# A change to a kernel

A Trainium2 kernel in raw Bass. Each change is traced through the code before it is run; then its result is given, and at the end why.

## The inputs

From the reference program:

~~~python
kernel_name = 'mk_adaln_d1_jaxref_r4_516c7d'
~~~

The reference program's inputs, by name, type and shape:

~~~text
L0_attn_x: float32 [2, 1024, 512]
L0_attn_W_K: float32 [16, 128, 512]
L0_attn_W_Q: float32 [16, 128, 512]
L0_attn_W_V: float32 [16, 128, 512]
L0_attn_W_O: float32 [512, 2048]
L0_ffn_Wg: float32 [512, 8]
L0_ffn_bg: float32 [8]
L0_ffn_Wgate: float32 [6, 512, 256]
L0_ffn_bgate: float32 [6, 256]
L0_ffn_Wup: float32 [6, 512, 256]
L0_ffn_bup: float32 [6, 256]
L0_ffn_Wdown: float32 [6, 256, 512]
L0_ffn_bdown: float32 [6, 512]
L0_ffn_Ws_up: float32 [512, 512]
L0_ffn_bs_up: float32 [512]
L0_ffn_Ws_down: float32 [512, 512]
L0_ffn_bs_down: float32 [512]
L0_c: float32 [2, 512]
L0_wmod: float32 [512, 3072]
~~~

## The kernel

This version passes the check below. Parts that the changes do not touch are left out, as marked.

~~~python
from contextlib import ExitStack
import concourse.bass as bass
from concourse import mybir
F32 = mybir.dt.float32
F32R = mybir.dt.float32r
ACT = mybir.ActivationFunctionType
ALU = mybir.AluOpType
AX = mybir.AxisListType
P = 128
EPS = 1e-5
MASKED = -1e10
def block_kernel(nc, x_in, w_attn, w_mod, c_T, w_router, b_router, w_routed, w_shared_up, w_shared_down,
                 b_shared_up, b_down, out):
    B, S, D = x_in.shape
    H = w_attn.shape[0]
    DC = D // P
    QT = S // P
    NT = B * QT
    W = 512
    NG = S // W
    TG = B * NG
    TPG = W // P
    E = b_router.shape[0]
    NR = w_routed.shape[0]
    NSH = w_shared_down.shape[0]
    NM = NSH + NR
    HC = w_shared_down.shape[2] // D
    HID = HC * P
    SCALE = float(P) ** -0.5
    TOPK = NR
    y_dram = nc.dram_tensor("y_scratch", (B, S, D), F32, kind="Internal").ap()
    x2_dram = nc.dram_tensor("x2_scratch", (B, S, D), F32, kind="Internal").ap()
    def tiles(dram, group):
        b, g = divmod(group, NG)
        return dram[b, g * W:(g + 1) * W, :].rearrange("(t p) d -> p t d", p=P)
# ... lines 36 to 38 left out
    with ExitStack() as ctx:
        def sb(name, shape, dt, c=ctx):
            return c.enter_context(nc.sbuf_tensor(name, shape, dt))
        def sem(name):
            return ctx.enter_context(nc.semaphore(name))
        ident = sb("ident", [P, P], F32)
# ... lines 45 to 50 left out
        sc = sb("sc", [P, DC, B], F32)
        sc_wide = sb("sc_wide", [P, DC * B, P], F32)
        NLN = 2 * TG
        st = sb("st", [P, NLN, TPG, 6], F32)
# ... lines 55 to 125 stand in the diff
        mix = sb("mix", [P, NT, 1 + NR], F32)
        rank = sb("rank", [P, NT, E], F32)
        gs = sb("gs", [P, NT, E], F32)
# ... lines 129 to 134 left out
        ps_s = [ps(f"ps_s{k}", [P, 2, W]) for k in range(2)]
        ps_t = [ps(f"ps_t{k}", [P, W]) for k in range(2)]
# ... lines 137 to 142 stand in the diff
        WO_BANK = [0, 1, 0, 1, 1, 0, 0, 1]
        P_BANK = [0, 1, 0, 1, 0, 1, 0, 1, 1, 0, 0, 1]
        def score_pieces(i):
            return (1, P * (i + 1)) if P * (i + 1) <= W else (2, P * (i + 1) // 2)
# ... lines 147 to 150 left out
        ps_gu = [[ps_s[c][:, k, :] for k in range(2)] for c in range(2)]
        ps_d = [ps_t[0], ps_t[1], ps_g[0], ps_g[1]]
# ... lines 153 to 156 left out
        wmod_loaded = [sem(f"wmod_loaded{v}") for v in range(6)]
# ... lines 158 to 164 left out
        x_loaded = [sem(f"x_loaded{g}") for g in range(NG)]
# ... lines 166 to 169 left out
        ln_rstd = sem("ln_rstd")
        xn_ready = sem("xn_ready")
# ... lines 172 to 177 stand in the diff
        wqkv_rounded = sem("wqkv_rounded")
        wqkv_split = sem("wqkv_split")
        wo_rounded = sem("wo_rounded")
        wo_split = sem("wo_split")
        proj_done = sem("proj_done")
        qk_hi_done = sem("qk_hi_done")
        qk_lo_done = sem("qk_lo_done")
        vT_copied = sem("vT_copied")
        vtr_done = sem("vtr_done")
# ... lines 187 to 195 left out
        pv_done = sem("pv_done")
# ... lines 197 to 199 left out
        wo_done = sem("wo_done")
        acc_done = sem("acc_done")
# ... lines 202 to 209 stand in the diff
        wr_rounded = sem("wr_rounded")
        wr_split = sem("wr_split")
# ... lines 212 to 216 left out
        bd_step = sem("bd_step")
# ... lines 218 to 226 left out
        mixT_done = sem("mixT_done")
        mixT_read = sem("mixT_read")
        bias_done = sem("bias_done")
        bias_added = sem("bias_added")
# ... lines 231 to 237 left out
        F_added = sem("F_added")
# ... lines 239 to 242 left out
        UNITS = H
        ATT = B * UNITS
        @block.sync
        def _(sp):
            sp.dma_start(cT[:, :, :], c_T).then_inc(cT_loaded, 16)
            mod_v = w_mod.rearrange("(k p) n -> p k n", p=P)
            def load_mod(v, dst):
                sp.dma_start(dst, mod_v[:, :, v * D:(v + 1) * D]).then_inc(wmod_loaded[v], 16)
            def load_x(b):
                for g in range(NG):
                    sp.dma_start(x_sb[:, g], tiles(x_in, NG * b + g)).then_inc(x_loaded[g], 16)
# ... lines 254 to 260 left out
            def stream(U, head_qkv, head_wo, par):
                if head_qkv is not None:
                    sp.wait_ge(wqkv_split, 3 * U + 6)
                    load_qkv(head_qkv, 1 - par)
# ... lines 265 to 273 stand in the diff
            load_mod(2, wmod[:, 2])
            sp.wait_ge(wqkv_split, 3)
            load_qkv(2, 0)
            for b in range(B):
# ... lines 278 to 281 left out
                more = b + 1 < B
                stream(u0 + UNITS - 4, UNITS - 1, UNITS - 2, 0)
                stream(u0 + UNITS - 3, 0 if more else None, UNITS - 1, 1)
                if more:
                    stream(u0 + UNITS - 2, 1, 0, 0)
                    sp.wait_ge(score_done, QT * (u0 + UNITS - 1))
                    load_x(b + 1)
# ... lines 289 to 306 stand in the diff
            load_shared(0)
# ... lines 308 to 324 stand in the diff
            sp.wait_ge(gd_split, NSH)
# ... lines 326 to 345 left out
        def _(pool):
# ... lines 347 to 359 left out
            nc.gpsimd.affine_select(out=rest_rows[:, :], in_=rest_rows[:, :], compare_op=ALU.is_ge, fill=0.0,
                                    base=-NB, pattern=[[-1, 1]], channel_multiplier=1).then_inc(const_done, 1)
            pool.wait_ge(const_done, 4)
            nc.gpsimd.affine_select(out=rest_rows[:, :], in_=rest_rows[:, :], compare_op=ALU.is_ge, fill=0.0,
                                    base=2 * NB - 1, pattern=[[-1, 1]], channel_multiplier=-1) \
# ... lines 365 to 375 stand in the diff
                    nc.gpsimd.tensor_tensor(wqkv_lo[:, k], wqkv_raw[:, par, k], wqkv_hi[:, k].bitcast(F32),
                                            ALU.subtract).then_inc(wqkv_split, 1)
            def split_wo(unit, par, loads, first=False):
                pool.wait_ge(wo_loaded[par], 16 * loads)
# ... lines 380 to 385 left out
            half = UNITS // 2
            for b in range(B):
                u0 = b * UNITS
                if b == 0:
                    split_qkv(0, 0, 1, first=True)
# ... lines 391 to 397 stand in the diff
                    split_wo(u0 + 1 + 2 * it, 1, b * half + it + 1)
                    split_qkv(u0 + 3 + 2 * it, 1, b * half + it + 2)
                    split_wo(u0 + 2 + 2 * it, 0, b * half + it + 2)
# ... lines 401 to 407 stand in the diff
                                    ALU.subtract).then_inc(wr_split, 1)
            def split_slice(m, par):
                pool.wait_ge(wf_loaded, 32 * m + 32)
                hi, lo = w_gd[par]
                round_to(hi[:, :, :], wf_raw[:, 0:2]).then_inc(gd_rounded, 1)
                pool.wait_ge(gd_rounded, m + 1)
                nc.gpsimd.tensor_tensor(lo[:, :, :], wf_raw[:, 0:2], hi[:, :, :].bitcast(F32), ALU.subtract) \
                  .then_inc(gd_split, 1)
            def split_up(n, par):
                hi, lo = w_up[par]
                round_to(hi[:, :, :], wf_raw[:, 2:3]).then_inc(up_rounded, 1)
                round_to(bgu[par][:, :, :], bgu_raw).then_inc(bgu_ready, 1)
                pool.wait_ge(up_rounded, n + 1)
# ... lines 421 to 428 stand in the diff
                for par in range(2):
                    m = 2 * it + par + NSH
                    pool.wait_ge(down_done, NT * (m - 1))
# ... lines 432 to 434 left out
        def _(act):
            nc_act = nc.scalar
            act.wait_ge(cT_loaded, 16)
            nc_act.activation(sc[:, :, :], cT[:, :, :], ACT.Exp, scale=-1.0).then_inc(silu_exp, 1)
            def layer_norm_sd(G):
                act.wait_ge(ln_var, G + 1)
                nc_act.activation(sd[:, G], sd[:, G], ACT.Sqrt).then_inc(ln_sd, 1)
            def layer_norm_out(G, dst_hi, col, banks, vec, b, chunks=range(DC)):
                for dc in chunks:
                    act.wait_ge(lnT_done, DC * G + dc + 1)
# ... lines 445 to 454 stand in the diff
                    dst = (q_hi, k_hi)[k // 2][par]
                    nc_act.activation(dst[:, g * W:(g + 1) * W], bank, ACT.Copy,
                                      scale=SCALE if k < 2 else 1.0).then_inc(qk_hi_done, 1)
                else:
                    nc_act.activation(vT[:, g, :], bank, ACT.Copy).then_inc(vT_copied, 1)
# ... lines 460 to 478 left out
            def slot(U, par, has_prev=True, has_next=True, also=lambda i: None):
# ... lines 480 to 504 left out
                if has_next:
# ... lines 506 to 511 stand in the diff
            def next_sd(b):
# ... lines 513 to 532 stand in the diff
                with act.Fori(0, UNITS // 2 - 1) as it:
# ... lines 534 to 546 left out
            def hidden_hi(step, tg, shared=False):
                for c in range(HC):
                    if shared:
                        act.wait_ge(silu_done, HC * step + c + 1)
                    else:
# ... lines 552 to 561 stand in the diff
                        normalise(tg + 1, range(DC // HC * c, DC // HC * (c + 1)))
                    silu(tg, c, lambda c: bsu[:, 0, c:c + 1], first=(tg == 0))
                hidden_hi(tg, tg, shared=True)
                if tg + 2 < TG:
                    layer_norm_sd(TG + tg + 2)
# ... lines 567 to 579 stand in the diff
                    n = 2 * it + par
# ... lines 581 to 586 left out
        def _(dve):
# ... lines 588 to 599 left out
            def layer_norm_stats(G, src):
                for t in range(TPG):
                    v.bn_stats(st[:, G, t], src[:, t]).then_inc(ln_stat, 1)
                for t in range(TPG):
                    dve.wait_ge(ln_stat, TPG * G + t + 1)
# ... lines 605 to 620 stand in the diff
                dve.wait_ge(mod_done, count)
                mod_ps = bank[:, 0:4 * DC * B].rearrange("p (v b) -> p v b", b=B)
                for vec in vecs:
                    rows = slice(vec * DC, (vec + 1) * DC)
                    last = v.tensor_scalar_add(mod_cols[:, rows], mod_ps[:, rows], float(vec % 2))
                last.then_inc(mod_read, 1)
            def gate_row(n, dst, bank, count):
# ... lines 628 to 630 left out
                v.tensor_scalar_add(dst, dst, -1.0).then_inc(gate_step, 1)
                dve.wait_ge(gate_step, 3 * n + 2)
                v.tensor_tensor(bank, bank, dst, ALU.mult).then_inc(gate_step, 1)
# ... lines 634 to 643 stand in the diff
                                       scalar=SCALE if k < 2 else 1.0, in1=hi[par][:, cols].bitcast(F32),
                                       op0=ALU.mult, op1=ALU.subtract).then_inc(qk_lo_done, 1)
            def v_rest(unit, par, g, bank):
# ... lines 647 to 650 left out
            def row_max(unit, i):
                pieces, n = score_pieces(i)
                bank = ps_s[i % 2]
                at = P * i - (pieces - 1) * n
# ... lines 655 to 679 left out
            def slot(U, par, has_prev=True, has_next=True, also=lambda i: None):
# ... lines 681 to 719 left out
                if has_next:
                    v_rest(U + 1, 1 - par, 1, ps_t[1])
                    row_max(U + 1, 0)
# ... lines 723 to 734 stand in the diff
                        if i in (1, 2):
# ... lines 736 to 749 stand in the diff
                if b == 0:
# ... lines 751 to 759 stand in the diff
                if b > 0:
                    last = QT * u0 - QT
# ... lines 762 to 769 stand in the diff
                    for n in range(B):
                        gate_row(n, ga_row[:, n], ps_g[n % 2][:, :], 2 + n)
# ... lines 772 to 777 left out
                slot(u0 + UNITS - 1, 1, has_next=False, also=ahead(b))
                if b + 1 < B:
                    layer_norm_rest(NG * (b + 1), hT_hi, hT_lo, 0, LN_BANKS[0])
# ... lines 781 to 792 stand in the diff
                    for c in range(HC):
                        dve.wait_ge(up_done, HC * step - HC * TG * NSH + c + 1)
                        dve.wait_ge(silu_done, HC * step + c + 1)
# ... lines 796 to 803 left out
            def add_down(m, tg, col=None):
                for k in range(TPG):
                    t = TPG * tg + k
                    dve.wait_ge(down_done, NT * m + t + 1)
                    if col is None:
                        if m == 0:
                            v.tensor_copy(F[:, t], ps_d[k][:, :]).then_inc(F_added, 1)
                        else:
                            dve.wait_ge(F_added, NT * (m - 1) + t + 1)
                            v.tensor_tensor(F[:, t], F[:, t], ps_d[k][:, :], ALU.add).then_inc(F_added, 1)
                    else:
                        dve.wait_ge(F_added, NT * m - NT + t + 1)
                        v.scalar_tensor_tensor(out=F[:, t], in0=ps_d[k][:, :],
# ... lines 817 to 823 stand in the diff
                v.scalar_tensor_tensor(out=bd_raw[:, :], in0=bd[:, :].bitcast(F32), scalar=rest_rows[0:3 * NB, :],
                                       in1=bd_raw[:, :], op0=ALU.mult, op1=ALU.add).then_inc(bd_step, 1)
                dve.wait_ge(bd_step, 2)
                v.tensor_copy(bd[:, :], bd_raw[:, :]).then_inc(bd_step, 1)
            def route():
# ... lines 829 to 863 left out
                v.tensor_tensor(mix[:, :, 1:1 + NR], rank[:, :, 0:NR], ginv[:, :, None].to_broadcast([P, NT, NR]),
                                ALU.mult).then_inc(mix_ready, 1)
                dve.wait_ge(mix_ready, 2)
                for part in range(2):
                    v.tensor_copy(mix3[:, :, part * NB:(part + 1) * NB], mix[:, :, :]).then_inc(mix3_step, 1)
# ... lines 869 to 908 stand in the diff
                    dve.wait_ge(F_added, NT * (NM - 1) + t + 1)
                    v.tensor_tensor(F[:, t], F[:, t], gb_row[:, tg // NG], ALU.mult).then_inc(F_scaled, 1)
# ... lines 911 to 913 left out
            def expert(n, m, par, last=False):
                for tg in range(TG):
# ... lines 916 to 918 left out
                    else:
# ... lines 920 to 925 stand in the diff
                    dve.wait_ge(bgu_ready, n + 1)
                    expert(n, NSH + n, par)
# ... lines 928 to 934 left out
        def _(pe):
            mm = nc.tensor.matmul
# ... lines 937 to 942 left out
            order = [0, 1, 3, 4]
            def mod_columns(n, w, bank):
                mod_ps = bank[:, 0:4 * DC * B].rearrange("p (v b) -> p v b", b=B)
                pe.wait_ge(wmod_loaded[order[n]], 16)
                for dc in range(DC):
                    for k in range(DC):
                        last = mm(mod_ps[:, n * DC + dc, :], w[:, k, dc * P:(dc + 1) * P],
                                  sc[:, k, :], start=(k == 0), stop=(k == DC - 1))
                return last
# ... lines 952 to 1029 left out
            def slot(U, par, has_prev=True, has_next=True, also=None):
# ... lines 1031 to 1150 left out
                p_transpose(U, 7, p_used)
                if has_next:
# ... lines 1153 to 1159 stand in the diff
                def used(dc):
                    if g == 0:
# ... lines 1162 to 1175 left out
            for b in range(B):
                u0 = b * UNITS
                if b == 0:
                    normalised_T(0, 0)
# ... lines 1180 to 1188 stand in the diff
                scores(u0, 0, 0)
                scores(u0, 0, 1)
# ... lines 1191 to 1214 left out
            def gate_chunk(step, par, tg, c, shared=False, first=False):
                for k in range(1 if shared else 2):
                    if not first:
                        pe.wait_ge((silu_done, hid_lo_done)[k], HC * step - HC + c + 1)
                    hi, lo = (w_gd, w_up)[k][par]
                    for dc in range(DC):
                        at = dc * HID + c * P
# ... lines 1222 to 1225 left out
            def gates_up(step, m, par, tg, shared=False):
                if tg == 0:
                    pe.wait_ge(gd_split, m + 1)
                    if not shared:
# ... lines 1230 to 1236 stand in the diff
                        pe.wait_ge(gateT_ready, tg + 2 if tg + 1 < TG else TG)
                    if isinstance(m, int) and m == 0 and tg == TG - 1 and k == 0:
                        pe.wait_ge(route_step, 1)
                    if isinstance(m, int) and m == 0 and tg == 0:
                        if k == 0:
                            pe.wait_ge(gateT_ready, 1)
                            pe.wait_ge(mod_read, 2 + 2 * B)
                    else:
                        pe.wait_ge(F_added, NT * m + TPG * (tg - 1) + k + 1)
# ... lines 1246 to 1252 stand in the diff
                    if tg == 0:
                        if dc == 0:
# ... lines 1255 to 1288 left out
            pe.wait_ge(F_added, NT - 2 * TPG + 1)
            gate_T = gateT[:, :, :].rearrange("e g w -> e (g w)")
            for t in range(NT):
# ... lines 1292 to 1320 stand in the diff
                    for tg in range(TG):
# ... lines 1322 to 1327 left out
def kernel(**inputs):
# ... lines 1329 to 1332 left out
    H, Dh, D = a["attn_W_Q"].shape
    DC = D // P
    NR, _, HID = a["ffn_Wgate"].shape
    HC = HID // P
    NSH = a["ffn_Ws_up"].shape[1] // HID
# ... lines 1338 to 1366 left out
~~~

## The check

Each version is built for the chip and then run in the instruction-level simulator with its race detector on. The run must end, and the outputs must be finite and agree with the reference within bounds. A version can fail by a data race, a semaphore race, a deadlock, NaN or inf, wrong values, a read of memory that it has not written, or a refusal by the build. The simulator fills memory that was never written with NaN and refuses most reads of bytes that still belong to an earlier tile. The race detector takes semaphore waits and drains, with what follows from them, as order. Queue order serves between TensorE's matmuls and transposes, except in the row-tile case below; on another engine it does not order a compute instruction's write after an earlier compute instruction's read, whatever the distance. It also counts as data races, when nothing orders them, two engines on one PSUM bank and 32-partition quadrant, reads included; two matmuls from different row tiles of one tiling mode into one bank and quadrant; and two Pool instructions in which different Q7 cores both read or both write the same 16 partitions, the cores being counted from each operand's start partition. A wait on an engine's compute instruction covers its earlier compute instructions. Most reads of SBUF or PSUM bytes last written under another tensor's name are refused, padding included.

## Change 1, to the kernel above

~~~diff
--- before.py
+++ after.py
@@ -55,71 +55,73 @@
         mv = sb("mv", [P, NLN, TPG, 2], F32)
         sd = sb("sd", [P, NLN, TPG], F32)
         rstd = sb("rstd", [P, NLN, TPG], F32)
+        w_gd = [None, None]
+        with ExitStack() as y:
+            acc = sb("acc", [P, QT, D], F32, y)
+        w_gd[1] = [sb(f"w_gd_{part}1", [P, 2, HC * D], F32R) for part in ("hi", "lo")]
         attn = ExitStack()
         hT_hi = sb("hT_hi", [P, DC, S], F32R, attn)
         hT_lo = sb("hT_lo", [P, DC, S], F32R, attn)
-        q_hi, q_lo, k_hi, k_lo = [], [], [], []
-        for par in range(2):
-            if par == 0:
-                with ExitStack() as ln:
-                    x_sb = sb("x_sb", [P, NG, TPG, D], F32, ln)
-            q_hi.append(sb(f"q_hi{par}", [P, S], F32R, attn))
-            q_lo.append(sb(f"q_lo{par}", [P, S], F32R, attn))
-            k_hi.append(sb(f"k_hi{par}", [P, S], F32R, attn))
-            k_lo.append(sb(f"k_lo{par}", [P, S], F32R, attn))
-        v_hi = [sb(f"v_hi{par}", [P, QT, P], F32R, attn) for par in range(2)]
-        v_lo = [sb(f"v_lo{par}", [P, QT, P], F32R, attn) for par in range(2)]
+        with ExitStack() as ln:
+            x_sb = sb("x_sb", [P, NG, TPG, D], F32, ln)
+        def qk(par):
+            return [sb(f"{name}{par}", [P, S], F32R, attn) for name in ("q_hi", "q_lo", "k_hi", "k_lo")]
+        def values_sb(par):
+            return [sb(f"{name}{par}", [P, QT, P], F32R, attn) for name in ("v_hi", "v_lo")]
+        qk_even = qk(0)
         vT = sb("vT", [P, NG, W], F32, attn)
         wqkv_raw = sb("wqkv_raw", [P, 2, 3, DC, P], F32, attn)
-        wo_raw = sb("wo_raw", [P, 2, D], F32, attn)
         wqkv_hi = sb("wqkv_hi", [P, 3, DC, P], F32R, attn)
         wqkv_lo = sb("wqkv_lo", [P, 3, DC, P], F32R, attn)
+        v_even = values_sb(0)
+        q_hi, q_lo, k_hi, k_lo = zip(qk_even, qk(1))
+        v_hi, v_lo = zip(v_even, values_sb(1))
+        wo_raw = sb("wo_raw", [P, 2, D], F32, attn)
         wo_hi = sb("wo_hi", [P, D], F32R, attn)
         wo_lo = sb("wo_lo", [P, D], F32R, attn)
         probs = sb("probs", [P, 2, S], F32, attn)
         z_hi = sb("z_hi", [P, S], F32R, attn)
         z_lo = sb("z_lo", [P, S], F32R, attn)
-        acc = sb("acc", [P, QT, D], F32, attn)
+        with ExitStack() as mod:
+            wmod = sb("wmod", [P, 3, DC, D], F32, mod)
+            mod_rows = sb("mod_rows", [B, 2, D], F32, mod)
+        pT_hi = [sb(f"pT_hi{g}", [P, 4 * (g + 1), W], F32R, attn) for g in range(NG)]
+        pT_lo = [sb(f"pT_lo{g}", [P, 4 * (g + 1), W], F32R, attn) for g in range(NG)]
         ga_row = sb("ga_row", [P, B, D], F32, attn)
         nmax = sb("nmax", [P, QT], F32, attn)
         rsum = sb("rsum", [P, 2, QT], F32, attn)
         rinv = sb("rinv", [P, 2, QT], F32, attn)
-        with ExitStack() as mod:
-            wmod = sb("wmod", [P, 3, DC, D], F32, mod)
-        pT_hi = [sb(f"pT_hi{g}", [P, 4 * (g + 1), W], F32R, attn) for g in range(NG)]
-        pT_lo = [sb(f"pT_lo{g}", [P, 4 * (g + 1), W], F32R, attn) for g in range(NG)]
         attn.close()
         F = sb("F", [P, NT, D], F32)
         wmod2 = F[:, 0:3 * DC].rearrange("p (v k) d -> p v k d", k=DC)
+        yb = F[:, 3 * TPG:4 * TPG]
+        y_of = [yb] * NG + [acc[:, TPG * g:TPG * (g + 1)] for g in range(NG)]
         with ExitStack() as ln:
             xb = sb("xb", [P, 2, TPG, D], F32, ln)
         w_up = [[sb(f"w_up_{part}{par}", [P, 1, HC * D], F32R) for part in ("hi", "lo")] for par in range(2)]
         route_tmp = xb[:, 0].rearrange("p t d -> p (t d)")
-        h2_hi = sb("h2_hi", [P, DC, B * S], F32R)
-        with ExitStack() as ln:
-            early = sb("early", [P, DC, B * S], F32, ln)
-        h2_lo = sb("h2_lo", [P, DC, B * S], F32R)
-        yb = [F[:, 3 * TPG:4 * TPG], early[:, :, (TG - 1) * W:TG * W]]
         wf_land = sb("wf_land", [P, 3 * HC * D + 2 * HC], F32)
         wf_raw = wf_land[:, 0:3 * HC * D].rearrange("p (a f) -> p a f", a=3)
         bgu_raw = wf_land[:, 3 * HC * D:].rearrange("p (a c) -> p a c", a=2)
-        with ExitStack() as end:
-            x2b = sb("x2b", [P, 2, TPG, D], F32, end)
-        w_gd = [[sb(f"w_gd_{part}{par}", [P, 2, HC * D], F32R) for part in ("hi", "lo")] for par in range(2)]
-        hid_hi = [sb(f"hid_hi{par}", [P, HC, W], F32R) for par in range(2)]
-        hid_lo = [sb(f"hid_lo{par}", [P, HC, W], F32R) for par in range(2)]
-        hid = sb("hid", [P, HC, W], F32)
-        gb_row = sb("gb_row", [P, B, D], F32)
         wr_raw = sb("wr_raw", [P, DC, E], F32)
         wr_hi = sb("wr_hi", [P, DC, E], F32R)
         wr_lo = sb("wr_lo", [P, DC, E], F32R)
         br = sb("br", [E, 1], F32)
+        bsu = sb("bsu", [P, NSH, HC], F32)
+        with ExitStack() as end:
+            x2b = sb("x2b", [P, 2, TPG, D], F32, end)
+        w_gd[0] = [sb(f"w_gd_{part}0", [P, 2, HC * D], F32R) for part in ("hi", "lo")]
+        h2_hi = sb("h2_hi", [P, DC, B * S], F32R)
+        h2_lo = sb("h2_lo", [P, DC, B * S], F32R)
+        hid_hi = [sb(f"hid_hi{par}", [P, HC, W], F32R) for par in range(2)]
+        hid_lo = [sb(f"hid_lo{par}", [P, HC, W], F32R) for par in range(2)]
+        hid = sb("hid", [P, HC, W], F32)
         bgu = [sb(f"bgu{par}", [P, 2, HC], F32) for par in range(2)]
-        bsu = sb("bsu", [P, NSH, HC], F32)
         NB = 1 + NR
         with ExitStack() as gates:
             gateT = sb("gateT", [E, TG, W], F32, gates)
         wT = sb("wT", [3 * NB, TG, W], F32R)
+        gb_row = sb("gb_row", [P, B, D], F32)
         bd_raw = sb("bd_raw", [3 * NB, D], F32)
         bd = sb("bd", [3 * NB, D], F32R)
         mix3 = sb("mix3", [P, NT, 3 * NB], F32R)
@@ -137,6 +139,7 @@
         ps_g = [ps(f"ps_g{k}", [P, W]) for k in range(2)]
         S_BANKS = [ps_s[k // 2][:, k % 2, :] for k in range(4)]
         LN_BANKS = [S_BANKS, [ps_t[0][:, :], ps_t[1][:, :]] + S_BANKS[:2]]
+        FIRST_ORDER = [0, 2, 4, 1, 3, 5]
         FIRST_PROJ = [ps_g[0][:, :], ps_g[1][:, :]] + S_BANKS
         PROJ_BANK = [0, 0, 1, 0, 1, 1]
         PV_BANK = [0, 1]
@@ -172,6 +175,9 @@
         lnT_done = sem("lnT_done")
         ln_affine = sem("ln_affine")
         ln_hi = sem("ln_hi")
+        ln_hi_odd = sem("ln_hi_odd")
+        rows_done = sem("rows_done")
+        rows_copied = sem("rows_copied")
         ln_lo = sem("ln_lo")
         wqkv_loaded = [sem(f"wqkv_loaded{k}") for k in range(2)]
         wo_loaded = [sem(f"wo_loaded{k}") for k in range(2)]
@@ -202,8 +208,9 @@
         y_ready = sem("y_ready")
         y_stored = sem("y_stored")
         xb_loaded = [sem(f"xb_loaded{k}") for k in range(2)]
-        yb_loaded = [sem(f"yb_loaded{k}") for k in range(2)]
+        yb_loaded = sem("yb_loaded")
         small_loaded = sem("small_loaded")
+        bd_loaded = sem("bd_loaded")
         x2b_loaded = [sem(f"x2b_loaded{k}") for k in range(2)]
         x2_ready = sem("x2_ready")
         x2_stored = sem("x2_stored")
@@ -265,9 +272,11 @@
                 if head_wo is not None:
                     sp.wait_ge(wo_split, U + 1)
                     load_wo(head_wo, par)
-            for v in range(2):
-                load_mod(v, wmod[:, v])
-            load_x(0)
+            load_mod(0, wmod[:, 0])
+            sp.dma_start(x_sb[:, 0], tiles(x_in, 0)).then_inc(x_loaded[0], 16)
+            load_mod(1, wmod[:, 1])
+            for g in range(1, NG):
+                sp.dma_start(x_sb[:, g], tiles(x_in, g)).then_inc(x_loaded[g], 16)
             for head in range(2):
                 load_qkv(head, head)
                 load_wo(head, head)
@@ -289,18 +298,18 @@
                     stream(u0 + UNITS - 1, 2, 1, 1)
                 else:
                     sp.wait_ge(proj_done, 6 * ATT)
+                    sp.wait_ge(vtr_done, 2 * ATT)
                     sp.wait_ge(score_done, QT * (ATT - 1))
-                    sp.dma_start(xb[:, 0], tiles(x_in, 0)).then_inc(xb_loaded[0], 16)
-                    sp.dma_start(yb[0], tiles(y_dram, 0)).then_inc(yb_loaded[0], 16)
                     load_mod(3, wmod2[:, 0])
                     load_mod(4, wmod2[:, 1])
+                    sp.dma_start(xb[:, 0], tiles(x_in, 0)).then_inc(xb_loaded[0], 16)
+                    sp.dma_start(yb, tiles(y_dram, 0)).then_inc(yb_loaded, 16)
                     sp.dma_start(xb[:, 1], tiles(x_in, 1)).then_inc(xb_loaded[1], 16)
-                    load_mod(5, wmod2[:, 2])
-                for g in range(NG):
-                    sp.wait_ge(y_ready, QT * b + TPG * (g + 1))
-                    sp.dma_start(tiles(y_dram, NG * b + g), acc[:, TPG * g:TPG * (g + 1), :]).then_inc(y_stored, 16)
-            sp.wait_ge(y_stored, 16 * TG)
-            sp.dma_start(yb[1], tiles(y_dram, 1)).then_inc(yb_loaded[1], 16)
+                if more:
+                    for g in range(NG):
+                        sp.wait_ge(y_ready, QT * b + TPG * (g + 1))
+                        sp.dma_start(tiles(y_dram, NG * b + g), acc[:, TPG * g:TPG * (g + 1), :]) \
+                          .then_inc(y_stored, 16)
             def load_shared(m):
                 sp.dma_start(wf_raw[:, 0, :], w_shared_up[m]).then_inc(wf_loaded, 16)
                 sp.dma_start(wf_raw[:, 1, :], w_shared_down[m]).then_inc(wf_loaded, 16)
@@ -308,17 +317,21 @@
             sp.dma_start(wr_raw[:, :, :], w_router).then_inc(small_loaded, 16)
             sp.dma_start(br[:, :], b_router).then_inc(small_loaded, 16)
             sp.dma_start(bsu[:, :, :], b_shared_up).then_inc(small_loaded, 16)
-            for part in range(3):
-                sp.dma_start(bd_raw[part * NB:(part + 1) * NB, :], b_down).then_inc(small_loaded, 16)
+            load_mod(5, wmod2[:, 2])
             for tg in range(TG):
                 sp.wait_ge(x2_ready, tg + 1)
-                sp.dma_start(tiles(x2_dram, tg), yb[tg % 2]).then_inc(x2_stored, 16)
+                sp.dma_start(tiles(x2_dram, tg), y_of[tg]).then_inc(x2_stored, 16)
+                if tg + 1 < NG:
+                    sp.wait_ge(x2_stored, 16 * (tg + 1))
+                    sp.wait_ge(xn_ready, TPG * (TG + tg + 1))
+                    sp.dma_start(yb, tiles(y_dram, tg + 1)).then_inc(yb_loaded, 16)
                 if tg + 2 < TG:
                     sp.wait_ge(lnT_done, DC * (TG + tg + 1))
                     sp.dma_start(xb[:, tg % 2], tiles(x_in, tg + 2)).then_inc(xb_loaded[tg % 2], 16)
-                    sp.wait_ge(x2_stored, 16 * (tg + 1))
-                    sp.wait_ge(xn_ready, TPG * (TG + tg + 1))
-                    sp.dma_start(yb[tg % 2], tiles(y_dram, tg + 2)).then_inc(yb_loaded[tg % 2], 16)
+                if tg == 0:
+                    sp.wait_ge(y_ready, NT)
+                    for part in range(3):
+                        sp.dma_start(bd_raw[part * NB:(part + 1) * NB, :], b_down).then_inc(bd_loaded, 16)
                 if tg == 1:
                     sp.wait_ge(gd_split, 1)
                     load_shared(1)
@@ -365,11 +378,18 @@
               .then_inc(const_done, 1)
             def round_to(hi, raw):
                 return nc.gpsimd.tensor_tensor(hi, raw, ones.to_broadcast(list(raw.shape)), ALU.mult)
-            def split_qkv(unit, par, loads, first=False):
+            def layer_norm_apply(G, src, dst):
+                pool.wait_ge(ln_rstd, G + 1)
+                for t in range(TPG):
+                    nc.gpsimd.tensor_scalar(dst[:, t], src[:, t], mv[:, G, t, 0:1], rstd[:, G, t:t + 1],
+                                            ALU.subtract, ALU.mult).then_inc(xn_ready, 1)
+            def split_qkv(unit, par, loads, first=False, after_all=False):
                 for k in range(3):
                     if k == 0:
                         pool.wait_ge(wqkv_loaded[par], 16 * loads)
-                    if not first:
+                    if after_all:
+                        pool.wait_ge(proj_done, 6 * unit)
+                    elif not first:
                         pool.wait_ge(proj_done, 6 * unit - 6 + 2 * k + 2)
                     round_to(wqkv_hi[:, k], wqkv_raw[:, par, k]).then_inc(wqkv_rounded, 1)
                     pool.wait_ge(wqkv_rounded, 3 * unit + k + 1)
@@ -391,7 +411,7 @@
                 else:
                     pool.wait_ge(y_stored, 16 * NG * b)
                 nc.gpsimd.memset(acc[:, :, :], 0.0).then_inc(acc_zeroed, 1)
-                split_qkv(u0 + 1, 1, b * half + 1)
+                split_qkv(u0 + 1, 1, b * half + 1, after_all=True)
                 split_wo(u0, 0, b * half + 1, first=(b == 0))
                 with pool.Fori(0, half - 1) as it:
                     split_qkv(u0 + 2 + 2 * it, 0, b * half + it + 2)
@@ -401,7 +421,21 @@
                 if b + 1 < B:
                     split_qkv(u0 + UNITS, 0, (b + 1) * half + 1)
                 split_wo(u0 + UNITS - 1, 1, (b + 1) * half)
-            pool.wait_ge(small_loaded, 16 * 6)
+                if b + 1 < B:
+                    for g in range(NG):
+                        layer_norm_apply(NG * (b + 1) + g, x_sb[:, g], x_sb[:, g])
+            def add_x(tg):
+                pool.wait_ge(xb_loaded[tg % 2], 16 * (tg // 2 + 1))
+                if tg < NG:
+                    pool.wait_ge(yb_loaded, 16 * (tg + 1))
+                else:
+                    pool.wait_ge(y_ready, TPG * (tg + 1))
+                nc.gpsimd.tensor_tensor(y_of[tg], y_of[tg], xb[:, tg % 2], ALU.add).then_inc(x2_ready, 1)
+            def add_and_apply(tg):
+                add_x(tg)
+                layer_norm_apply(TG + tg, y_of[tg], xb[:, tg % 2])
+            add_and_apply(0)
+            pool.wait_ge(small_loaded, 16 * 3)
             round_to(wr_hi[:, :, :], wr_raw[:, :, :]).then_inc(wr_rounded, 1)
             pool.wait_ge(wr_rounded, 1)
             nc.gpsimd.tensor_tensor(wr_lo[:, :, :], wr_raw[:, :, :], wr_hi[:, :, :].bitcast(F32),
@@ -421,8 +455,12 @@
                 pool.wait_ge(gd_split, n + NSH + 1)
                 nc.gpsimd.tensor_tensor(lo[:, :, :], wf_raw[:, 2:3], hi[:, :, :].bitcast(F32), ALU.subtract) \
                   .then_inc(up_split, 1)
-            for m in range(NSH):
-                split_slice(m, m % 2)
+            pool.wait_ge(pv_done, 2 * (ATT - 1))
+            split_slice(0, 0)
+            for tg in range(1, TG):
+                add_and_apply(tg)
+            pool.wait_ge(x2_stored, 16 * TG)
+            split_slice(1, 1)
             nc.gpsimd.memset(ones, 1.0).then_inc(up_split, 1)
             pool.wait_ge(mix_ready, 2)
             with pool.Fori(0, NR // 2) as it:
@@ -445,10 +483,11 @@
                     bank = banks[dc % len(banks)]
                     nc_act.activation(bank, bank, ACT.Identity, bias=mod_cols[:, vec * DC + dc, b:b + 1],
                                       scale=mod_cols[:, (vec + 1) * DC + dc, b:b + 1]).then_inc(ln_affine, 1)
-                    act.wait_ge(ln_affine, DC * G + dc + 1)
-                    nc_act.activation(dst_hi[:, dc, col:col + W], bank, ACT.Copy).then_inc(ln_hi, 1)
-            def proj_hi(unit, par, k, banks=[ps_g[n][:, :] for n in PROJ_BANK]):
-                act.wait_ge(proj_done, 6 * unit + k + 1)
+                    if dc % 2 == 0:
+                        act.wait_ge(ln_affine, DC * G + dc + 1)
+                        nc_act.activation(dst_hi[:, dc, col:col + W], bank, ACT.Copy).then_inc(ln_hi, 1)
+            def proj_hi(unit, par, k, banks=[ps_g[n][:, :] for n in PROJ_BANK], order=range(6)):
+                act.wait_ge(proj_done, 6 * unit + order.index(k) + 1)
                 g = k % NG
                 bank = banks[k]
                 if k < 4:
@@ -506,6 +545,7 @@
                     v_round(U + 1, 1 - par, 0, ps_t[0])
                 softmax_exp(U, par, 7)
                 p_round(U, 6)
+                also(6)
                 if has_next:
                     v_round(U + 1, 1 - par, 1, ps_t[1])
                 p_round(U, 7)
@@ -513,20 +553,23 @@
                 def also(i):
                     if b + 1 < B and i in (3, 4):
                         layer_norm_sd(NG * (b + 1) + i - 3)
-                    elif b + 1 == B and i == 4:
+                    elif b + 1 == B and i == 6:
                         layer_norm_sd(TG)
                 return also
             for b in range(B):
                 u0 = b * UNITS
                 if b == 0:
-                    for g in range(NG):
-                        layer_norm_sd(g)
+                    layer_norm_sd(0)
+                    for n in range(2):
+                        act.wait_ge(rows_done, n + 1)
+                        nc_act.activation(mod_rows[:, n, :], ps_g[n][0:B, :], ACT.Copy).then_inc(rows_copied, 1)
                     act.wait_ge(mod_read, 1)
+                    layer_norm_sd(1)
                     layer_norm_out(0, hT_hi, 0, LN_BANKS[0], 0, 0)
                 for g in range(1, NG):
                     layer_norm_out(NG * b + g, hT_hi, g * W, LN_BANKS[g], 0, b)
-                for k in range(6):
-                    proj_hi(u0, 0, k, FIRST_PROJ)
+                for k in FIRST_ORDER:
+                    proj_hi(u0, 0, k, FIRST_PROJ, FIRST_ORDER)
                 for g in range(NG):
                     v_round(u0, 0, g, ps_t[g])
                 slot(u0, 0, has_prev=False)
@@ -552,10 +595,11 @@
                         act.wait_ge(hidden_ready, HC * step - HC * TG * NSH + c + 1)
                     nc_act.activation(hid_hi[tg % 2][:, c, :], hid[:, c, :], ACT.Copy).then_inc(hid_hi_done, 1)
             act.wait_ge(mod_read, 2 + B)
-            act.wait_ge(y_stored, 16 * TG)
+            act.wait_ge(acc_done, QT * ATT)
             normalise(0, range(DC))
             layer_norm_sd(TG + 1)
-            act.wait_ge(small_loaded, 16 * 6)
+            act.wait_ge(small_loaded, 16 * 3)
+            act.wait_ge(y_ready, NT)
             for tg in range(TG):
                 for c in range(HC):
                     if tg + 1 < TG:
@@ -567,13 +611,19 @@
                 act.wait_ge(router_done, tg + 1)
                 nc_act.activation(gateT[:, tg, :], ps_d[tg][0:E, :], ACT.Identity, bias=br[:, 0:1]) \
                       .then_inc(gateT_ready, 1)
+            def copy_mixT(tg):
+                act.wait_ge(mixT_done, tg + 1)
+                nc_act.activation(wT[:, tg, :], ps_gu[tg % 2][1][0:3 * NB, :], ACT.Copy).then_inc(mixT_read, 1)
             for m in range(1, NSH):
                 for tg in range(TG):
-                    if m == 1 and tg == 2:
+                    if m == 1 and tg == 0:
                         act.wait_ge(route_shift, 1)
                         nc_act.activation(sel[:, :, :], gs[:, :, :], ACT.Exp).then_inc(route_exp, 1)
                     for c in range(HC):
                         silu(TG * m + tg, c, lambda c: bsu[:, m, c:c + 1])
+                    if m == 1 and tg < 2:
+                        copy_mixT(2 * tg)
+                        copy_mixT(2 * tg + 1)
                     hidden_hi(TG * m + tg, tg, shared=True)
             with act.Fori(0, NR // 2) as it:
                 for par in range(2):
@@ -605,16 +655,23 @@
                     v.bn_aggr(mv[:, G, t], st[:, G, t]).then_inc(ln_agg, 1)
                 dve.wait_ge(ln_agg, TPG * (G + 1))
                 v.tensor_scalar_add(sd[:, G], mv[:, G, :, 1], EPS).then_inc(ln_var, 1)
-            def layer_norm_apply(G, src, dst):
+            def layer_norm_rstd(G):
                 dve.wait_ge(ln_sd, G + 1)
                 v.reciprocal(rstd[:, G], sd[:, G]).then_inc(ln_rstd, 1)
+            def layer_norm_apply(G, src, dst):
+                layer_norm_rstd(G)
                 dve.wait_ge(ln_rstd, G + 1)
                 for t in range(TPG):
                     v.tensor_scalar(dst[:, t], src[:, t], mv[:, G, t, 0:1], rstd[:, G, t:t + 1],
                                     ALU.subtract, ALU.mult).then_inc(xn_ready, 1)
             def layer_norm_rest(G, dst_hi, dst_lo, col, banks, chunks=range(DC)):
                 for dc in chunks:
-                    dve.wait_ge(ln_hi, DC * G + dc + 1)
+                    if dc % 2 == 0:
+                        dve.wait_ge(ln_hi, (DC * G + dc) // 2 + 1)
+                    else:
+                        dve.wait_ge(ln_affine, DC * G + dc + 1)
+                        v.tensor_copy(dst_hi[:, dc, col:col + W], banks[dc % len(banks)]).then_inc(ln_hi_odd, 1)
+                        dve.wait_ge(ln_hi_odd, (DC * G + dc) // 2 + 1)
                     v.tensor_tensor(dst_lo[:, dc, col:col + W], banks[dc % len(banks)],
                                     dst_hi[:, dc, col:col + W].bitcast(F32), ALU.subtract).then_inc(ln_lo, 1)
             def modulation_columns(vecs, count, bank):
@@ -634,10 +691,10 @@
                 dve.wait_ge(gate_step, 3 * n + 3)
                 v.scalar_tensor_tensor(out=dst, in0=bank, scalar=0.25, in1=dst, op0=ALU.max, op1=ALU.mult) \
                  .then_inc(mod_read, 1)
-            def proj_lo(unit, par, k, banks=[ps_g[n][:, :] for n in PROJ_BANK]):
+            def proj_lo(unit, par, k, banks=[ps_g[n][:, :] for n in PROJ_BANK], order=range(4)):
                 if k >= 4:
                     return
-                dve.wait_ge(qk_hi_done, 4 * unit + k + 1)
+                dve.wait_ge(qk_hi_done, 4 * unit + order.index(k) + 1)
                 cols = slice((k % NG) * W, (k % NG + 1) * W)
                 hi, lo = ((q_hi, q_lo), (k_hi, k_lo))[k // 2]
                 v.scalar_tensor_tensor(out=lo[par][:, cols], in0=banks[k],
@@ -723,12 +780,9 @@
                 add_out(U, par, 3)
                 p_rest(U, 7)
                 also(7)
-            def add_x(tg):
-                dve.wait_ge(xb_loaded[tg % 2], 16 * (tg // 2 + 1))
-                dve.wait_ge(yb_loaded[tg % 2], 16 * (tg // 2 + 1))
-                v.tensor_tensor(yb[tg % 2], yb[tg % 2], xb[:, tg % 2], ALU.add).then_inc(x2_ready, 1)
+            def stats_x2(tg):
                 dve.wait_ge(x2_ready, tg + 1)
-                layer_norm_stats(TG + tg, yb[tg % 2])
+                layer_norm_stats(TG + tg, y_of[tg])
             def ahead(b):
                 def also(i):
                     if b + 1 < B:
@@ -736,14 +790,14 @@
                             dve.wait_ge(x_loaded[i - 1], 16 * (b + 2))
                             layer_norm_stats(NG * (b + 1) + i - 1, x_sb[:, i - 1])
                         if i in (4, 5):
-                            layer_norm_apply(NG * (b + 1) + i - 4, x_sb[:, i - 4], x_sb[:, i - 4])
+                            layer_norm_rstd(NG * (b + 1) + i - 4)
                     else:
-                        if i == 2:
-                            add_x(0)
                         if i == 4:
                             modulation_columns((2, 3), 2 + B, ps_g[0][:, :])
-                        if i == 5:
-                            layer_norm_apply(TG, yb[0], xb[:, 0])
+                        if i == 6:
+                            stats_x2(0)
+                        if i == 7:
+                            layer_norm_rstd(TG)
                 return also
             for b in range(B):
                 u0 = b * UNITS
@@ -751,9 +805,11 @@
                     for g in range(NG):
                         dve.wait_ge(x_loaded[g], 16)
                         layer_norm_stats(g, x_sb[:, g])
-                    for g in range(NG):
+                        if g == 0:
+                            layer_norm_apply(g, x_sb[:, g], x_sb[:, g])
+                    modulation_columns((0, 1), 1, ps_t[0][:, :])
+                    for g in range(1, NG):
                         layer_norm_apply(g, x_sb[:, g], x_sb[:, g])
-                    modulation_columns((0, 1), 1, ps_t[0][:, :])
                     layer_norm_rest(0, hT_hi, hT_lo, 0, LN_BANKS[0])
                 for g in range(1, NG):
                     layer_norm_rest(NG * b + g, hT_hi, hT_lo, g * W, LN_BANKS[g])
@@ -762,8 +818,9 @@
                     for t in range(QT):
                         dve.wait_ge(acc_done, last + t + 1)
                         v.tensor_tensor(acc[:, t], acc[:, t], ga_row[:, b - 1], ALU.mult).then_inc(y_ready, 1)
-                for k in range(4):
-                    proj_lo(u0, 0, k, FIRST_PROJ)
+                order = [k for k in FIRST_ORDER if k < 4]
+                for k in order:
+                    proj_lo(u0, 0, k, FIRST_PROJ, order)
                 for g in range(NG):
                     v_rest(u0, 0, g, ps_t[g])
                 if b == 0:
@@ -781,12 +838,7 @@
                 z_rest(u0 + UNITS - 1, 1, 1)
                 for t in range(TPG, QT):
                     add_out(u0 + UNITS - 1, 1, t)
-            for t in range(QT):
-                dve.wait_ge(acc_done, QT * (ATT - 1) + t + 1)
-                v.tensor_tensor(acc[:, t], acc[:, t], ga_row[:, B - 1], ALU.mult).then_inc(y_ready, 1)
             def normalise_rest(tg):
-                if tg == TG - 1:
-                    dve.wait_ge(x2_stored, 16 * TG)
                 layer_norm_rest(TG + tg, h2_hi, h2_lo, tg * W, LN2_BANKS[min(tg, 1)])
             def hidden(step, tg, par=None):
                 if par is not None:
@@ -817,7 +869,7 @@
                                                scalar=mix[:, t, bass.ds(col, 1)], in1=F[:, t],
                                                op0=ALU.mult, op1=ALU.add).then_inc(F_added, 1)
             def split_biases():
-                dve.wait_ge(small_loaded, 16 * 6)
+                dve.wait_ge(bd_loaded, 16 * 3)
                 v.tensor_copy(bd[:, :], bd_raw[:, :]).then_inc(bd_step, 1)
                 dve.wait_ge(bd_step, 1)
                 dve.wait_ge(const_done, 5)
@@ -869,40 +921,41 @@
                 dve.wait_ge(mix3_step, 2)
                 v.tensor_tensor(mix3[:, :, 2 * NB:3 * NB], mix[:, :, :], mix3[:, :, 0:NB].bitcast(F32),
                                 ALU.subtract).then_inc(mix3_step, 1)
-            dve.wait_ge(y_stored, 16 * TG)
-            add_x(1)
             normalise_rest(0)
-            layer_norm_apply(TG + 1, yb[1], xb[:, 1])
+            for t in range(QT):
+                dve.wait_ge(acc_done, QT * (ATT - 1) + t + 1)
+                v.tensor_tensor(acc[:, t], acc[:, t], ga_row[:, B - 1], ALU.mult).then_inc(y_ready, 1)
+            stats_x2(1)
+            layer_norm_rstd(TG + 1)
             for tg in range(TG):
                 if tg + 1 < TG:
                     normalise_rest(tg + 1)
                 if tg + 2 < TG:
-                    add_x(tg + 2)
+                    stats_x2(tg + 2)
                 hidden(tg, tg)
                 if tg + 2 < TG:
-                    layer_norm_apply(TG + tg + 2, yb[tg % 2], xb[:, tg % 2])
+                    layer_norm_rstd(TG + tg + 2)
                 if tg == 0:
                     for n in range(B):
                         gate_row(B + n, gb_row[:, n], ps_g[n][:, :], 3 + B + n)
                 else:
+                    if tg == TG - 1:
+                        split_biases()
                     add_down(0, tg - 1)
-            split_biases()
             dve.wait_ge(gateT_back, 1)
             v.tensor_copy(gs[:, :, :], ps_d[0][:, 0:NT * E].rearrange("p (t e) -> p t e", e=E)) \
              .then_inc(route_step, 1)
+            route()
+            dve.wait_ge(x2_stored, 16 * NG)
             for step in range(TG, NSH * TG):
+                if step == NSH * TG - 1:
+                    for k in range(TPG):
+                        t = NT - TPG + k
+                        dve.wait_ge(bias_done, k + 1)
+                        dve.wait_ge(F_added, t + 1)
+                        v.tensor_tensor(F[:, t], F[:, t], ps_d[k][:, :], ALU.add).then_inc(bias_added, 1)
                 hidden(step, step % TG)
-                if step == NSH * TG - 1:
-                    for tg in range(TG):
-                        dve.wait_ge(mixT_done, tg + 1)
-                        v.tensor_copy(wT[:, tg, :], ps_gu[tg % 2][1][0:3 * NB, :]).then_inc(mixT_read, 1)
                 add_down((step - 1) // TG, (step - 1) % TG)
-                if step == TG + 1:
-                    route()
-            for t in range(NT):
-                dve.wait_ge(bias_done, t + 1)
-                dve.wait_ge(F_added, NT * (NSH - 1) - TPG + t + 1 if t >= NT - TPG else NT * (NSH - 1) + t + 1)
-                v.tensor_tensor(F[:, t], F[:, t], ps_d[t % TPG][:, :], ALU.add).then_inc(bias_added, 1)
             def finish(tg):
                 dve.wait_ge(x2b_loaded[tg % 2], 16 * (tg // 2 + 1))
                 for t in range(TPG * tg, TPG * (tg + 1)):
@@ -920,6 +973,7 @@
                         add_down(m, tg - 1, n + 1)
                         if last:
                             finish(tg - 1)
+            dve.wait_ge(bias_added, TPG)
             with dve.Fori(0, NR // 2 - 1) as it:
                 for par in range(2):
                     n = 2 * it + par
@@ -1153,7 +1207,16 @@
                     score_read(U, 7)
                     scores(N, Q, 1)
             for n in range(2):
-                last = mod_columns(n, wmod[:, n], ps_t[0][:, :])
+                pe.wait_ge(wmod_loaded[n], 16)
+                for k in range(DC):
+                    last = mm(ps_g[n][0:B, :], sc[:, k, :], wmod[:, n, k, :], start=(k == 0), stop=(k == DC - 1))
+                last.then_inc(rows_done, 1)
+            for n in range(2):
+                pe.wait_ge(rows_copied, n + 1)
+                for dc in range(DC):
+                    at = (n * DC + dc) * B
+                    last = nc.tensor.transpose(ps_t[0][:, at:at + B], mod_rows[:, n, dc * P:(dc + 1) * P],
+                                               ident[0:B, 0:B])
             last.then_inc(mod_done, 1)
             def normalised_T(b, g):
                 G = NG * b + g
@@ -1180,9 +1243,8 @@
                     normalised_T(0, 1)
                 else:
                     out_read(u0 - 1, QT - 1)
-                for k in range(6):
-                    if k < NG:
-                        pe.wait_ge(ln_lo, DC * (NG * b + k + 1))
+                for k in FIRST_ORDER:
+                    pe.wait_ge(ln_lo, DC * (NG * b + k % NG + 1))
                     project(u0, 0, k, FIRST_PROJ)
                 for g in range(NG):
                     v_transpose(u0, g, ps_t[g])
@@ -1230,7 +1292,7 @@
                         pe.wait_ge(up_split, m - NSH + 2)
                 for c in range(HC):
                     gate_chunk(step, par, tg, c, shared)
-            def down(step, m, par, tg):
+            def down(step, m, par, tg, biases=False):
                 pe.wait_ge(hid_lo_done, HC * step + HC)
                 for k in range(TPG):
                     if isinstance(m, int) and m == 0 and k == (tg + 1) % TG:
@@ -1246,7 +1308,9 @@
                     for c in range(HC):
                         last = product(ps_d[k][:, :], [h[tg % 2][:, c, k * P:(k + 1) * P] for h in (hid_hi, hid_lo)],
                                        [w[:, 1, c * D:(c + 1) * D] for w in w_gd[par]],
-                                       c == 0, c == HC - 1)
+                                       c == 0, c == HC - 1 and not biases)
+                    if biases:
+                        last = mm(ps_d[k][:, :], wT[:, tg, k * P:(k + 1) * P], bd[:, :], start=False, stop=True)
                     last.then_inc(down_done, 1)
             def normalised2_T(tg, chunks):
                 def used(dc):
@@ -1292,29 +1356,34 @@
                 last = nc.tensor.transpose(ps_d[0][:, t * E:(t + 1) * E], gate_T[:, t * P:(t + 1) * P],
                                            ident[0:E, 0:E])
             last.then_inc(gateT_back, 1)
+            def mix_transpose(tg):
+                for t in range(TPG):
+                    last = nc.tensor.transpose(ps_gu[tg % 2][1][0:3 * NB, t * P:(t + 1) * P],
+                                               mix3[:, TPG * tg + t, :].bitcast(F32), ident[:, :])
+                last.then_inc(mixT_done, 1)
             for step in range(TG, NSH * TG):
+                tg = step - TG
+                if tg == TG - 1:
+                    pe.wait_ge(mixT_read, TG)
+                    for k in range(TPG):
+                        pe.wait_ge(F_added, NT + TPG * (tg - 2) + k + 1)
+                        mm(ps_d[k][:, :], wT[:, tg, k * P:(k + 1) * P], bd[:, :], start=True, stop=True) \
+                          .then_inc(bias_done, 1)
                 gates_up(step, step // TG, step // TG % 2, step % TG, shared=True)
-                if step == NSH * TG - 1:
+                if tg == 0:
+                    down(step - 1, 0, 0, TG - 1)
                     pe.wait_ge(mix3_step, 3)
-                    for tg in range(TG):
-                        if tg >= 2:
-                            pe.wait_ge(mixT_read, tg - 1)
-                        for t in range(TPG):
-                            last = nc.tensor.transpose(ps_gu[tg % 2][1][0:3 * NB, t * P:(t + 1) * P],
-                                                       mix3[:, TPG * tg + t, :].bitcast(F32), ident[:, :])
-                        last.then_inc(mixT_done, 1)
-                down(step - 1, (step - 1) // TG, (step - 1) // TG % 2, (step - 1) % TG)
-            w_T = wT[:, :, :].rearrange("e g w -> e (g w)")
-            pe.wait_ge(bd_step, 3)
-            pe.wait_ge(mixT_read, TG)
-            for t in range(NT):
-                if t < TPG:
-                    pe.wait_ge(F_added, NT * (NSH - 1) + NT - 2 * TPG + t + 1)
+                    mix_transpose(0)
+                    mix_transpose(1)
                 else:
-                    pe.wait_ge(bias_added, t - TPG + 1)
-                mm(ps_d[t % TPG][:, :], w_T[:, t * P:(t + 1) * P], bd[:, :], start=True, stop=True) \
-                  .then_inc(bias_done, 1)
-            pe.wait_ge(bias_added, NT)
+                    if tg == 1:
+                        pe.wait_ge(mixT_read, 2)
+                        pe.wait_ge(bd_step, 3)
+                        mix_transpose(2)
+                        mix_transpose(3)
+                    if tg == TG - 1:
+                        pe.wait_ge(bias_added, TPG)
+                    down(step - 1, 1, 1, tg - 1, biases=True)
             with pe.Fori(0, NR // 2) as it:
                 for par in range(2):
                     m = NSH + 2 * it + par
~~~

### Trace

1. Hunks in order.
   - SBUF: `acc` is overlaid by `w_gd[1]`. `x_sb` lies under `qk_even`, `wmod` and the new `mod_rows` under `pT_*`. `yb` is now one buffer, `F[:, 12:16]` (4 tiles), and `y_of` is `[yb, yb, acc[0:4], acc[4:8]]`.
   - New semaphores: `ln_hi_odd`, `rows_done`, `rows_copied`, `bd_loaded`; `yb_loaded` becomes a single semaphore.
   - SP: reordered first loads, x2 store loop, late `bd_raw` load.
   - Pool: takes over `add_x` and `layer_norm_apply` from batch 1 on; `split_qkv(after_all)`.
   - ACT: even chunks only in `ln_hi`, row copies, `copy_mixT`.
   - DVE: odd chunks, `stats_x2`, moved `y_ready` loop, `route` moved, new `x2_stored` wait, bias only for the last group.
   - PE: modulation rows plus transposes, `FIRST_ORDER`, mix transposes, biases folded into `down`.

   The code suggests B=2, S=1024, D=512, so NG=2, QT=8, TG=4, TPG=4, DC=4, NT=16; NSH=2, and HC=2 fits `ps_gu`, which has two banks for each of two chunks.

2. Modulation rows. PE writes `ps_g[n][0:B, :]` with `sc[:, k, :]` stationary (M=2, N=512, one bank) and increments `rows_done`. ACT copies to `mod_rows` and PE waits `rows_copied, n + 1`. The column `at = (n * DC + dc) * B` matches the `(v b)` view that `modulation_columns` reads. Does the chain lock? ACT runs `layer_norm_sd(0)`, copies, waits `mod_read` 1, then `layer_norm_sd(1)`. DVE runs stats 0, apply 0, stats 1, columns, apply 1. No wait points backward. Reuse of `ps_t[0]` by group 1 follows `xn_ready`, now raised after the column read.

3. Odd and even chunks. For G=0, dc=0 waits `ln_hi` 1, dc=1 waits `ln_affine` 2 and `ln_hi_odd` 1, dc=2 waits `ln_hi` 2, dc=3 waits `ln_hi_odd` 2. For G=1, dc=0 gives (4)//2+1 = 3. The counts match, and DVE touches a bank only after ACT's access to it.

4. First projections. Order 0,2,4,1,3,5: `order.index(k) + 1` gives `proj_done` 1..6, and DVE's filtered order 0,2,1,3 matches `qk_hi_done`. Does Pool overwrite `wqkv_hi` too early for unit 1? `after_all` waits `proj_done` 6, which closes that.

5. Overlays. Does `w_gd[0]` hit live `v_hi0`? With HC=2 it ends a little past `v_hi0`'s start; `pool.wait_ge(pv_done, 2 * (ATT - 1))` covers the last even unit. `wf_land` covers `vT` and part of `wqkv_raw`; SP waits `vtr_done, 2 * ATT` and `proj_done, 6 * ATT`. `xb` over `qk_even` waits `score_done, QT * (ATT - 1)`. `F` over `hT` is covered by `proj_done`. `h2_*` writes start after `acc_done, QT * ATT`.

6. `acc` under `w_gd[1]`. `acc` is 16 KiB, and at HC=2 the pair is 16 KiB, `hi` over tiles 0-3 and `lo` over 4-7. Pool waits `x2_stored, 16 * TG` = 64, the total of all four stores. Pool's own reads: tiles 0-3 in the apply for tg=2 are covered by `ln_rstd` for tg=3 through `normalise_rest(2)`. Tiles 4-7 are covered by `gd_rounded` 2, an own-engine wait after that apply. No race shows here.

7. `yb` reload. Store 0 is issued at `x2_ready` 1; SP then waits `x2_stored` 16 and `xn_ready` 4*(4+0+1)=20 before loading tile 1. DVE's stats precede through `ln_rstd`. Batch-0 `y_dram` stores precede through Pool's `y_stored` 32 wait, which gates batch 1. `yb_loaded` never has two loads in flight.

8. Remaining x2 stores.
   - tg=1: `if tg + 1 < NG` is 2 < 2, false. The store of `yb` is issued with no wait on `x2_stored` between it and store 2; SP waits `lnT_done` 24, loads `xb[1]`, waits `gd_split` 1.
   - tg=2 and tg=3: SP waits `x2_ready` 3 and 4 and stores from `acc`, all to the one `x2_stored`.
   - Pool's `add_x(2)` and `add_x(3)` use `acc`, so nothing makes store 2 wait for store 1 to finish.

9. DVE then waits `dve.wait_ge(x2_stored, 16 * NG)` = 32 after `route()`, to free `F[:, 12:16]` before `add_down(0, 3)` overwrites what store 1 reads. Can other increments meet it? Store 0 is known complete (16). Stores 1 and 2 can be in flight together. The Trainium skill's DMA page states that completion is not FIFO per issuing engine, and that two DMAs in flight sharing a semaphore let a later one's early increments fill the count. So by the count alone, 32 can be reached with increments of store 2 while store 1 still reads `yb`. The removed wait, `sp.wait_ge(x2_stored, 16 * (tg + 1))` at tg=1, used to come before store 2.

10. Could another path already order store 1's completion before this DVE wait? Pool's 64 wait is released through `gd_split` 2, which PE needs in `gates_up` for step 4. DVE's `route()` needs `gateT_back`, issued by PE before that loop, and `route_exp`, which needs ACT's earlier work and `route_shift`. No printed line passes Pool's wait to DVE before its 32 wait.

11. Biases and mix transposes. `mix_transpose(2)` waits `mixT_read` 2; the last group's biases go to `ps_d` at tg=3 after `F_added` 16+4+k+1, satisfied by `add_down(1, 1)` at step 6. DVE adds them and PE waits `bias_added` 4. ACT's `copy_mixT` at step 4 needs `mixT_done`, needing `mix3_step` from `route`, which needs `route_exp` issued earlier by ACT. No cycle is found.

12. Weighing. Layout, counts and liveness hold as far as printed; whether DVE's `also(6)` is called lies in left-out lines. The likely fault is the intermediate threshold of 32 on `x2_stored`. It would be an ambiguity of increments; a data race on `F[:, 12:16]` is its consequence. The forecast is a semaphore race.

Verdict before the run: it fails with a semaphore race (chance of passing: 22 in 100).

### Result

The version failed with a data race.

~~~text
PsumBankConflict: PSUM bank conflict (core 0): PE WRITE(ps_s0) and the earlier Activation WRITE(ps_s0) both use PSUM bank 0, partitions 0-31, and nothing orders them: the earlier instruction is Activation instruction #15 and engine PE is only synchronized with Activation instructions through #11.
Prior Instruction I-679 : ACT Activation wait:S[lnT_done]>=7 out=[dt.float32@ps_s0_set:[[1024, 128], [1, 512]]] in=[dt.float32@ps_s0_set:[[1024, 128], [1, 512]], dt.float32@mod_cols_set+4:[[32, 128], [1, 1]], dt.float32@mod_cols_set+12:[[32, 128], [1, 1]], 0] func=ActivationFunctionType.Identity  update:S[ln_affine]++1
Current Instruction I-4417 :  PE Matmult wait:S[wqkv_split]>=2 out=[dt.float32@ps_s0_set:[[1024, 128], [1, 512]]] in=[dt.float32r@hT_hi_set:[[4096, 128], [1, 512]], dt.float32r@wqkv_hi_set+512:[[1536, 128], [1, 128]]] start_tensor_calc=True stop_tensor_calc=False tile_size=(128, 128) tile_position=(0, 0) 
~~~

## Trying a fix

ACT #15 is the Identity of group 1, dc=2: `lnT_done` 7 = 4*1+2+1, and `LN_BANKS[1][2]` is `S_BANKS[0]`. The PE matmul reads `hT_hi` from column 0, waits `wqkv_split` 2 and writes that bank, so it is k=2. `FIRST_ORDER` puts k=2 before k=1, when `ln_lo` was awaited only to 4, group 0's total; formerly k=1 awaited 8 first. Step 4 checked counts, not banks. Early projections 0, 2, 4 need banks that group 1 does not use. Moving k=2 to `ps_g[1]` and k=1 to `S_BANKS[0]` supplies this and keeps the early start; k=3 already follows 8, and k=4 uses `S_BANKS[2]`. Separately, for step 9's threshold of 32 on `x2_stored`, SP awaits store 1 before store 2.

~~~diff
--- before.py
+++ after.py
@@ -141,5 +141,5 @@
         LN_BANKS = [S_BANKS, [ps_t[0][:, :], ps_t[1][:, :]] + S_BANKS[:2]]
         FIRST_ORDER = [0, 2, 4, 1, 3, 5]
-        FIRST_PROJ = [ps_g[0][:, :], ps_g[1][:, :]] + S_BANKS
+        FIRST_PROJ = [ps_g[0][:, :], S_BANKS[0], ps_g[1][:, :]] + S_BANKS[1:]
         PROJ_BANK = [0, 0, 1, 0, 1, 1]
         PV_BANK = [0, 1]
@@ -322,6 +322,7 @@
                 sp.wait_ge(x2_ready, tg + 1)
                 sp.dma_start(tiles(x2_dram, tg), y_of[tg]).then_inc(x2_stored, 16)
+                if tg < NG:
+                    sp.wait_ge(x2_stored, 16 * (tg + 1))
                 if tg + 1 < NG:
-                    sp.wait_ge(x2_stored, 16 * (tg + 1))
                     sp.wait_ge(xn_ready, TPG * (TG + tg + 1))
                     sp.dma_start(yb, tiles(y_dram, tg + 1)).then_inc(yb_loaded, 16)
~~~

Projections 0, 2 and 4 now write `ps_g[0]`, `ps_g[1]` and `S_BANKS[2]`, none used by group 1; the others follow `ln_lo` 8. ACT and DVE index the same list by k, so no count changes. Stores 2 and 3 follow 32 on `x2_stored`, so DVE's wait is unambiguous. In the second batch `ps_g[1]` is written sooner; `out_read` likely covers its last reader. Other faults may hide behind the early stop. Chance of passing: 66 in 100.

The patched version passed the check.

The pass confirms the two edits together; neither was run alone, nor was the patched version run on a chip. The bank map cures the PSUM fault and keeps the early projections. The added `x2_stored` wait is more order than the bytes of `F` need, and gives up the overlap of store 1 with store 2. That `out_read` frees `ps_g[1]` in the second batch remains a guess at left-out lines.

## Why change 1 failed

The rule, given by the check and the Trainium skill's PSUM page, is that two engines may not touch one bank and quadrant unordered. Before the change, the wait for both groups' `ln_lo` stood ahead of every projection into `S_BANKS`. A chip could be harmed: accesses that meet in time raise `PSUM_COLLISION`, and the projection can overwrite group 1's transposed chunk before ACT and DVE have read it.

The trace in hindsight. Step 4 missed the fault, though the counts it gives hold. It matched `order.index(k) + 1` and Pool's `after_all`, but never mapped `FIRST_PROJ` by k against `LN_BANKS[1]`. The printed `S_BANKS[:2]` and the new `k % NG` wait showed the overlap.

Step 12 is false where it names the `x2_stored` threshold as the fault that the run would report. The failing run reported no fault in the wait for `x2_stored` 32, and the patched version no longer tests it. The claimed race on `F[:, 12:16]` does not follow. `add_down(0, 3)` waits `down_done`, which PE raises in `down(step - 1, 0, 0, TG - 1)`, issued after `gates_up` waited `gd_split` 2. Pool raises that only after `x2_stored, 16 * TG`. Step 10 looked for order before the 32 wait, not before the write.

To carry over. When matmuls are reordered or a wait is narrowed to one group, map each one's PSUM bank in the new order against the banks the other group still holds, and name the wait that frees each before its first write.
